# Gated scan layer, then an LSTM layer, with residual adds

A Trainium2 kernel in raw Bass, and a series of changes to it. Each change is traced through the code, then its result is given.

The tensor engine transposes the weights and `x` into `wT` and `xT`; then, for each batch, it forms three gate products per 128-row block, and the scalar, gpsimd and vector engines turn them into `hidden` by scans. The vector engine adds `hidden` into `xT`, after which the same `wh_parts` bytes are refilled with the recurrent weights as a float16 high and low part. The second layer runs over 8 chunks of 256 steps: input products go to `xw` as three bfloat16 parts, gpsimd copies four steps at a time into `xs`, and the tensor engine adds them and the recurrent products into two sets of PSUM banks. Per step the vector and scalar engines compute gates, cell and hidden state in the fixed orders `DVE_ORDER` and `ACT_ORDER`. All ordering between engines is by explicit semaphores, with the per-step ones counted back down every half block.

## The inputs

The reference program's inputs, by name, type and shape:

~~~text
x: float32 [2, 2048, 512]
cond_1024: float32 [2, 512]
L0_cond_W_f: float32 [512, 512]
L0_cond_b_f: float32 [512]
L0_cond_W_i: float32 [512, 512]
L0_cond_b_i: float32 [512]
L0_cond_W_h: float32 [512, 512]
L0_cond_b_h: float32 [512]
L1_cond_Wx: float32 [512, 2048]
L1_cond_Wh: float32 [512, 2048]
L1_cond_b: float32 [2048]
~~~

## The kernel

This version passes the check below.

~~~python
from contextlib import ExitStack
import concourse.bass as bass
from concourse import mybir
F32 = mybir.dt.float32
F16 = mybir.dt.float16
BF16 = mybir.dt.bfloat16
I32 = mybir.dt.int32
ALU = mybir.AluOpType
ACT = mybir.ActivationFunctionType
AX = mybir.AxisListType
RMAX = bass.bass_isa.ReduceOp.max
P = 128
BATCH, SEQ, D = 2, 2048, 512
NK = D // P
GATES = 4
NMG = NK * GATES
EPS = 1e-8
TC = 512
NTC = SEQ // TC
NW = 3
TILES = SEQ // P
XSLOTS = 8
CHUNK = 256
NCHUNK = SEQ // CHUNK
HALF = 4
BLOCK = 2 * HALF
NBLOCK = CHUNK // BLOCK
XW_STEP = GATES * BATCH
XW_PART = CHUNK * XW_STEP
XW_PAD = HALF * XW_STEP
NPART = 3
N_VEC = NW * NK + NMG + BATCH * NK
H_SCALE = 4096.0
G_COLS = 2 * BATCH
S_COLS = GATES * G_COLS
PE_ORDER = [(0, 0), (0, 1), (0, 2), (1, 0), (1, 1), (2, 0), (2, 1), (0, 3),
            (3, 0), (3, 1), (1, 2), (2, 2), (3, 2), (1, 3), (2, 3), (3, 3)]
DVE_ORDER = [("sum", 0), ("sum", 1), ("mul", 0), ("cell", 0), ("mul", 1), ("sum", 2), ("cell", 1),
             ("high", 0), ("h", 0), ("mul", 2), ("high", 1), ("low", 0), ("sum", 3), ("h", 1),
             ("cell", 2), ("low", 1), ("mul", 3), ("high", 2), ("h", 2), ("cell", 3), ("low", 2),
             ("high", 3), ("h", 3), ("low", 3)]
ACT_ORDER = [("cand", 0), ("sig", 0), ("cand", 1), ("sig", 1), ("tanh", 0), ("cand", 2),
             ("sig", 2), ("tanh", 1), ("cand", 3), ("sig", 3), ("tanh", 2), ("tanh", 3)]
LAST = {m: max(i for i, (_, mm) in enumerate(PE_ORDER) if mm == m) for m in range(NK)}
PE_DONE = sorted(range(NK), key=LAST.get)
def build(nc, x, cond, w_f, b_f, w_i, b_i, w_h, b_h, wx, wh, b1, out):
    ctx = ExitStack()
    with ctx:
        def sb(name, shape, dt):
            return ctx.enter_context(nc.sbuf_tensor(name, shape, dt))
        def sem(name):
            return ctx.enter_context(nc.semaphore(name))
        xT = sb("xT", [P, NK, BATCH, SEQ], F32)
        wx_sb = sb("wx_sb", [P, NK, GATES * D], F32)
        wh_parts = sb("wh_parts", [P, NK * NMG * 2 * P], F16)
        work = sb("work", [P, 12672], F32)
        small8 = sb("small8", [P, 2048], F32)
        pair_a = sb("pair_a", [P, 2, TC], F32)
        pair_b = sb("pair_b", [P, 2, TC], F32)
        rows8 = sb("rows8", [P, NK, D], F32)
        identf = sb("identf", [P, P], F32)
        identb = sb("identb", [P, P], BF16)
        vec_rows = sb("vec_rows", [N_VEC, P], F32)
        vecT = sb("vecT", [P, N_VEC], F32)
        bias1_scaled = sb("bias1_scaled", [P, GATES, NK], F32)
        scales = sb("scales", [P, 8], F32)
        h0_gates = sb("h0_gates", [P, NMG, BATCH], F32)
        biasT = vecT[:, 0:NW * NK].rearrange("p (w k) -> p w k", w=NW)
        bias1T = vecT[:, NW * NK:NW * NK + NMG].rearrange("p (g m) -> p g m", g=GATES)
        h0T = vecT[:, NW * NK + NMG:N_VEC].rearrange("p (b k) -> p b k", b=BATCH)
        wT = work[:, 0:NK * NW * D].rearrange("p (k w h) -> p k w h", k=NK, w=NW)
        ret = work[:, 6144:8192]
        new_info = work[:, 8192:10240]
        scaling = work[:, 10240:12288]
        hidden = wh_parts[:, :].bitcast(F32).rearrange("p (k t) -> p k t", k=NK)
        forget = small8[:, 0:2 * TC].rearrange("p (n t) -> p n t", n=2)
        inp = small8[:, 2 * TC:4 * TC].rearrange("p (n t) -> p n t", n=2)
        gate_sum, recip = pair_a[:, 0, :], pair_a[:, 1, :]
        forget_norm, input_norm = pair_b[:, 0, :], pair_b[:, 1, :]
        prefix = rows8[:, :, :].rearrange("p a b -> p (a b)")
        wh_f32 = wx_sb
        whp = wh_parts[:, :].rearrange("p (k n s j) -> p k n s j", k=NK, n=NMG, s=2)
        xw = work[:, :].bitcast(BF16)[:, 0:NK * NPART * (XW_PART + XW_PAD)]\
            .rearrange("p (m s c) -> p m s c", m=NK, s=NPART)
        hist = small8[:, :].rearrange("p (k b t) -> p k b t", k=NK, b=BATCH)
        h_parts = sb("h_parts", [P, 2, NK, G_COLS], F16)
        xs = sb("xs", [P, NK, NPART, XW_PAD], BF16)
        pre = sb("pre", [P, NK, XW_STEP], F32)
        gc = sb("gc", [P, NK, (GATES + 1) * BATCH], F32)
        uv = sb("uv", [P, NK, 2 * BATCH], F32)
        tanh_c = sb("tanh_c", [P, NK, BATCH], F32)
        h_half = sb("h_half", [P, 2, NK, BATCH, HALF], F32)
        scrap = sb("scrap", [P, 16], F32)
        ps = ctx.enter_context(nc.psum_tensor("ps", [P, 2, NK, 512], F32))
        ps8 = ps[:, :, :, :].rearrange("p s m c -> p (s m) c")
        consts = sem("consts")
        small_in = sem("small_in")
        w_in = [sem(f"w_in{w}") for w in range(NW)]
        x_in = [sem(f"x_in{s}") for s in range(BATCH * TILES // 4)]
        wh_in = sem("wh_in")
        wx_in = [sem(f"wx_in{k}") for k in range(NK)]
        vec_turned = sem("vec_turned")
        vec_ready = sem("vec_ready")
        turned = sem("turned")
        stored_act = sem("stored_act")
        stored_dve = sem("stored_dve")
        l0_products = sem("l0_products")
        l0_gates = sem("l0_gates")
        l0_recip = sem("l0_recip")
        l0_forget = sem("l0_forget")
        l0_ret = sem("l0_ret")
        l0_info = sem("l0_info")
        l0_step = sem("l0_step")
        l0_x1 = sem("l0_x1")
        wh_max = sem("wh_max")
        wh_max_all = sem("wh_max_all")
        scale_step = sem("scale_step")
        scales_ready = sem("scales_ready")
        wh_high = sem("wh_high")
        wh_low = sem("wh_low")
        h0_product = sem("h0_product")
        h0_ready = sem("h0_ready")
        state_zero = sem("state_zero")
        xw_product = sem("xw_product")
        xw_full = sem("xw_full")
        xw_step = sem("xw_step")
        xw_ready = sem("xw_ready")
        xs_first = sem("xs_first")
        first_added = sem("first_added")
        pool_passed = sem("pool_passed")
        y_ready = sem("y_ready")
        y_turned = sem("y_turned")
        y_rows = sem("y_rows")
        out_done = sem("out_done")
        pe_gates = [sem(f"pe_gates{s}") for s in range(2)]
        act_done = [sem(f"act_done{s}") for s in range(2)]
        dve_done = [sem(f"dve_done{s}") for s in range(2)]
        xs_added = [sem(f"xs_added{s}") for s in range(2)]
        pool_done = [sem(f"pool_done{s}") for s in range(2)]
        n_dve, n_act = len(DVE_ORDER), len(ACT_ORDER)
        def place(t):
            return (t % BLOCK) // HALF, t % HALF
        def wait_gates(eng, m, t):
            s, i = place(t)
            eng.wait_ge(pe_gates[s], i * NK + PE_DONE.index(m) + 1)
        def wait_act(eng, what, m, t):
            s, i = place(t)
            eng.wait_ge(act_done[s], i * n_act + ACT_ORDER.index((what, m)) + 1)
        def wait_dve(eng, what, m, t):
            s, i = place(t)
            eng.wait_ge(dve_done[s], i * n_dve + DVE_ORDER.index((what, m)) + 1)
        block = ctx.enter_context(nc.Block())
        @block.sync
        def _(sp):
            w_stage = wh_parts[:, :].bitcast(F32)[:, 0:NW * NK * D].rearrange("p (w c d) -> p w c d", w=NW, c=NK)
            for w, src in enumerate((w_f, w_i, w_h)):
                sp.dma_start(w_stage[:, w], src.rearrange("(c p) d -> p c d", p=P)).then_inc(w_in[w], 16)
            for n in range(BATCH * TILES // 4):
                b, q = divmod(n, TILES // 4)
                if n >= XSLOTS // 4:
                    sp.wait_ge(turned, NW * NK + 4 * (n - XSLOTS // 4 + 1))
                sp.dma_start(x_slots(work, n), x[b, q * 4 * P:(q + 1) * 4 * P, :]
                             .rearrange("(j p) d -> p j d", p=P)).then_inc(x_in[n], 16)
            sp.dma_start(wh_f32[:, :, :], wh.rearrange("(k p) n -> p k n", p=P)).then_inc(wh_in, 16)
            sp.wait_ge(h0_product, 1)
            for k in range(NK):
                sp.wait_ge(wh_low, k + 1)
                sp.dma_start(wx_sb[:, k, :], wx[k * P:(k + 1) * P, :]).then_inc(wx_in[k], 16)
            with sp.Fori(0, NCHUNK) as c:
                for q in range(4):
                    b, j = divmod(q, 2)
                    sp.wait_ge(y_rows, c * 4 + (q + 1))
                    sp.dma_start(out[b, bass.ds(c * CHUNK + j * P, P), :], rows8[:, q, :]).then_inc(out_done, 16)
            sp.wait_ge(out_done, NCHUNK * 4 * 16)
        @block.gpsimd
        def _(pool):
            pool.memset(identf[:, :], 0.0).then_inc(consts, 1)
            pool.memset(identb[:, :], 0.0).then_inc(consts, 1)
            pool.wait_ge(consts, 2)
            for ident in (identf, identb):
                pool.affine_select(out=ident[:, :], in_=ident[:, :], compare_op=ALU.not_equal, fill=1.0,
                                   base=0, pattern=[[-1, P]], channel_multiplier=1).then_inc(consts, 1)
            pool.wait_ge(wh_max, 1)
            pool.partition_all_reduce(scales[:, 1:2], scales[:, 0:1], P, RMAX).then_inc(wh_max_all, 1)
            with pool.Fori(0, BATCH) as b:
                for n in range(NK * NTC):
                    pool.wait_ge(l0_recip, b * (NK * NTC) + (n + 1))
                    pool.wait_ge(l0_ret, b * (NK * NTC) + n)
                    pool.tensor_tensor(forget_norm, forget[:, n % 2, :], recip, ALU.mult).then_inc(l0_forget, 1)
            with pool.Fori(0, NCHUNK) as c:
                pool.wait_ge(xw_ready, c * NMG + NMG)
                pool.sem_inc(pool_passed, 1)
                pool.tensor_copy(xs[:, :, :, :], xw[:, :, :, 0:XW_PAD]).then_inc(xs_first, 1)
                pool.wait_ge(first_added, c + 1)
                pool.wait_ge(y_turned, c * 4)
                pool.sem_inc(pool_passed, 1)
                with pool.Fori(0, NBLOCK) as blk:
                    for s in range(2):
                        pool.wait_ge(xs_added[1 - s], 1)
                        pool.tensor_copy(xs[:, :, :, :], xw[:, :, :, bass.ds(blk * (2 * XW_PAD) + (1 + s) * XW_PAD, XW_PAD)])\
                            .then_inc(pool_done[s], 1)
                        wait_dve(pool, "low", 3, s * HALF + HALF - 1)
                        pool.tensor_copy(hist[:, :, :, bass.ds(blk * BLOCK + s * HALF, HALF)],
                                         h_half[:, s]).then_inc(pool_done[s], 1)
        @block.scalar
        def _(act):
            for at, src in ((0, b_f), (NK, b_i), (2 * NK, b_h), (NW * NK, b1)):
                rows = src.shape[0] // P
                act.dma_start(vec_rows[at:at + rows, :], src.rearrange("(k p) -> k p", p=P)).then_inc(small_in, 16)
            act.dma_start(vec_rows[NW * NK + NMG:N_VEC, :], cond.rearrange("b (k p) -> (b k) p", p=P))\
               .then_inc(small_in, 16)
            for n in range(1, NW * NK + BATCH * TILES, 2):
                act.wait_ge(turned, n + 1)
                act.activation(turned_to(wT, xT, n), ps8[:, n % 8, :].rearrange("p (k t) -> p k t", k=NK),
                               ACT.Copy).then_inc(stored_act, 1)
            act.wait_ge(vec_turned, 1)
            act.activation(vecT[:, :], ps[:, 0, 0, 0:N_VEC], ACT.Copy).then_inc(vec_ready, 1)
            act.wait_ge(vec_ready, 1)
            with act.Fori(0, BATCH) as b:
                for n in range(NK * NTC):
                    m, q = divmod(n, NTC)
                    act.wait_ge(l0_products, b * (NK * NTC) + (n + 1))
                    if n >= 2:
                        act.wait_ge(l0_forget, b * (NK * NTC) + (n - 1))
                        act.wait_ge(l0_info, b * (NK * NTC) + (n - 1))
                    else:
                        act.wait_ge(l0_forget, b * (NK * NTC))
                        act.wait_ge(l0_info, b * (NK * NTC))
                    act.activation(forget[:, n % 2, :], ps[:, n % 2, 0, :], ACT.Sigmoid, bias=biasT[:, 0, m:m + 1])
                    act.activation(inp[:, n % 2, :], ps[:, n % 2, 1, :], ACT.Sigmoid, bias=biasT[:, 1, m:m + 1])\
                        .then_inc(l0_gates, 1)
                    act.wait_ge(l0_forget, b * (NK * NTC) + (n + 1))
                    if q == 0:
                        act.wait_ge(l0_x1, b * NK + m)
                    act.activation(ret[:, q * TC:(q + 1) * TC], forget_norm, ACT.Copy, bias=EPS).then_inc(l0_ret, 1)
            act.wait_ge(scales_ready, 1)
            act.wait_ge(xw_step, BATCH * NK)
            for k in range(NK):
                act.activation(whp[:, k, :, 0, :],
                               wh_f32[:, k, :].rearrange("p (n j) -> p n j", n=NMG),
                               ACT.Copy, scale=scales[:, 4:5]).then_inc(wh_high, 1)
            act.wait_ge(h0_product, 1)
            act.activation(h0_gates[:, :, :], ps[:, 0, 0, 0:NMG * BATCH].rearrange("p (n b) -> p n b", b=BATCH),
                           ACT.Copy, scale=scales[:, 5:6]).then_inc(h0_ready, 1)
            unscale = act.alloc_register("unscale")
            act.reg_load(unscale, scales[0:1, 6:7].bitcast(I32))
            act.wait_ge(state_zero, 2)
            with act.Fori(0, NCHUNK) as c:
                for n in range(NMG):
                    act.wait_ge(xw_product, c * NMG + (n + 1))
                    if n >= 2:
                        act.wait_ge(xw_ready, c * NMG + (n - 1))
                    act.activation(pair_a[:, n % 2, :], ps[:, 1, n % 4, :], ACT.Identity,
                                   bias=bias1_scaled[:, n % GATES, n // GATES:n // GATES + 1], scale=scales[:, 5:6]).then_inc(xw_full, 1)
                with act.Fori(0, NBLOCK) as blk:
                    for t in range(BLOCK):
                        done = act_done[place(t)[0]]
                        for what, m in ACT_ORDER:
                            if what == "cand":
                                wait_dve(act, "sum", m, t)
                                act.activation(gc[:, m, 6:8], pre[:, m, 6:8], ACT.Tanh, scale=unscale)\
                                    .then_inc(done, 1)
                            elif what == "sig":
                                act.activation(gc[:, m, 0:6], pre[:, m, 0:6], ACT.Sigmoid, scale=unscale)\
                                    .then_inc(done, 1)
                            else:
                                wait_dve(act, "cell", m, t)
                                act.activation(tanh_c[:, m, :], gc[:, m, 8:10], ACT.Tanh).then_inc(done, 1)
                act.wait_ge(out_done, c * (4 * 16))
                for q in range(4):
                    act.wait_ge(y_turned, c * 4 + (q + 1))
                    act.activation(rows8[:, q, :], ps[:, 0, q, :], ACT.Copy).then_inc(y_rows, 1)
        @block.vector
        def _(dve):
            for n in range(0, NW * NK + BATCH * TILES, 2):
                dve.wait_ge(turned, n + 1)
                dve.tensor_copy(turned_to(wT, xT, n), ps8[:, n % 8, :].rearrange("p (k t) -> p k t", k=NK))\
                    .then_inc(stored_dve, 1)
            dve.wait_ge(wh_in, 16)
            dve.tensor_reduce(scales[:, 0:1], wh_f32[:, :, :], axis=AX.XY, op=ALU.max,
                              apply_absolute_value=True).then_inc(wh_max, 1)
            dve.wait_ge(wh_max_all, 1)
            dve.tensor_scalar(scales[:, 2:3], scales[:, 1:2], 2.0 ** -46, 2.0 ** 100, ALU.max, ALU.min)\
                .then_inc(scale_step, 1)
            dve.wait_ge(scale_step, 1)
            dve.tensor_single_scalar(scales[:, 2:3].bitcast(I32), scales[:, 2:3].bitcast(I32), 0x7F800000,
                                     ALU.bitwise_and).then_inc(scale_step, 1)
            dve.wait_ge(scale_step, 2)
            dve.reciprocal(scales[:, 3:4], scales[:, 2:3]).then_inc(scale_step, 1)
            dve.wait_ge(scale_step, 3)
            dve.tensor_scalar(scales[:, 3:4], scales[:, 3:4], 1.5, None, ALU.mult).then_inc(scale_step, 1)
            dve.wait_ge(scale_step, 4)
            dve.tensor_single_scalar(scales[:, 3:4].bitcast(I32), scales[:, 3:4].bitcast(I32), 0x7F800000,
                                     ALU.bitwise_and).then_inc(scale_step, 1)
            dve.wait_ge(scale_step, 5)
            dve.tensor_scalar(scales[:, 4:5], scales[:, 3:4], 2.0 ** 14, None, ALU.mult).then_inc(scale_step, 1)
            dve.tensor_scalar(scales[:, 5:6], scales[:, 3:4], 2.0 ** 14 * H_SCALE, None, ALU.mult)\
                .then_inc(scale_step, 1)
            dve.tensor_scalar(scales[:, 6:7], scales[:, 2:3], 2.0 ** -14 / H_SCALE, None, ALU.mult)\
                .then_inc(scale_step, 1)
            dve.wait_ge(vec_ready, 1)
            dve.wait_ge(scale_step, 8)
            dve.tensor_scalar(bias1_scaled[:, :, :], bias1T, scales[:, 5:6], None, ALU.mult).then_inc(scales_ready, 1)
            per_tile, per_unit = 3, 4
            per_row = NK * (NTC * per_tile + per_unit)
            with dve.Fori(0, BATCH) as b:
                for m in range(NK):
                    first = m * (NTC * per_tile + per_unit)
                    for q in range(NTC):
                        n = m * NTC + q
                        base = first + q * per_tile
                        dve.wait_ge(l0_gates, b * (NK * NTC) + (n + 1))
                        dve.scalar_tensor_tensor(gate_sum, forget[:, n % 2, :], EPS, inp[:, n % 2, :],
                                                 ALU.add, ALU.add).then_inc(l0_step, 1)
                        dve.wait_ge(l0_step, b * per_row + (base + 1))
                        dve.wait_ge(l0_forget, b * (NK * NTC) + n)
                        dve.reciprocal(recip, gate_sum).then_inc(l0_recip, 1)
                        dve.wait_ge(l0_recip, b * (NK * NTC) + (n + 1))
                        dve.tensor_tensor(input_norm, inp[:, n % 2, :], recip, ALU.mult).then_inc(l0_step, 1)
                        dve.wait_ge(l0_step, b * per_row + (base + 2))
                        dve.scalar_tensor_tensor(new_info[:, q * TC:(q + 1) * TC], ps[:, n % 2, 2, :],
                                                 biasT[:, 2, m:m + 1], input_norm, ALU.add, ALU.mult)\
                            .then_inc(l0_info, 1)
                        dve.engine_nop().then_inc(l0_step, 1)
                    base = first + NTC * per_tile
                    dve.wait_ge(l0_ret, b * (NK * NTC) + (m + 1) * NTC)
                    dve.tensor_tensor_scan(scaling[:, ::-1], ret[:, ::-1], ret[:, ::-1], 1.0,
                                           ALU.mult, ALU.bypass).then_inc(l0_step, 1)
                    dve.tensor_tensor_scan(prefix, ret, ret, h0T[:, bass.ds(b, 1), m],
                                           ALU.mult, ALU.bypass).then_inc(l0_step, 1)
                    dve.wait_ge(l0_step, b * per_row + (base + 1))
                    dve.wait_ge(l0_info, b * (NK * NTC) + (m + 1) * NTC)
                    dve.tensor_tensor(scaling, scaling, new_info, ALU.mult).then_inc(l0_step, 1)
                    dve.wait_ge(l0_step, b * per_row + (base + 3))
                    dve.tensor_tensor_scan(hidden[:, m, :], scaling, scaling, 0.0, ALU.add, ALU.bypass)\
                        .then_inc(l0_step, 1)
                    dve.wait_ge(l0_step, b * per_row + (base + 4))
                    dve.tensor_tensor(hidden[:, m, :], hidden[:, m, :], prefix, ALU.add).then_inc(l0_x1, 1)
                dve.wait_ge(l0_products, b * (NK * NTC) + NK * NTC)
                dve.wait_ge(l0_x1, b * NK + NK)
                for m in range(NK):
                    dve.tensor_tensor(xT[:, m, bass.ds(b, 1), :].rearrange("p b t -> p (b t)"),
                                      xT[:, m, bass.ds(b, 1), :].rearrange("p b t -> p (b t)"),
                                      hidden[:, m, :], ALU.add).then_inc(xw_step, 1)
            for k in range(NK):
                dve.wait_ge(wh_high, k + 1)
                dve.scalar_tensor_tensor(whp[:, k, :, 1, :],
                                         wh_f32[:, k, :].rearrange("p (n j) -> p n j", n=NMG),
                                         scales[:, 4:5],
                                         whp[:, k, :, 0, :],
                                         ALU.mult, ALU.subtract).then_inc(wh_low, 1)
            dve.memset(h_parts[:, :, :, :], 0.0).then_inc(state_zero, 1)
            dve.memset(gc[:, :, :], 0.0).then_inc(state_zero, 1)
            dve.memset(xw[:, :, :, XW_PART:XW_PART + XW_PAD], 0.0).then_inc(scale_step, 1)
            dve.memset(scrap[:, 0:1], 0.0).then_inc(pe_gates[1], HALF * NK)
            dve.memset(scrap[:, 1:2], 0.0).then_inc(act_done[1], HALF * n_act)
            dve.memset(scrap[:, 2:3], 0.0).then_inc(xs_added[1], 1)
            dve.memset(scrap[:, 3:4], 0.0).then_inc(pool_done[1], 2)
            dve.memset(scrap[:, 4:5], 0.0).then_inc(dve_done[1], HALF * n_dve)
            dve.wait_ge(h0_ready, 1)
            with dve.Fori(0, NCHUNK) as c:
                for n in range(NMG):
                    m, g = divmod(n, GATES)
                    full = pair_a[:, n % 2, :]
                    rest = pair_b[:, n % 2, :]
                    steps = BATCH * NK + c * (NMG * 4) + n * 4
                    def part(i):
                        return xw[:, m, i, 0:XW_PART].rearrange("p (t g b) -> p g b t", g=GATES, b=BATCH)[:, g]
                    def bt(ap):
                        return ap.rearrange("p (b t) -> p b t", b=BATCH)
                    dve.wait_ge(xw_full, c * NMG + (n + 1))
                    dve.tensor_tensor(bt(full)[:, :, 0], bt(full)[:, :, 0], h0_gates[:, n, :], ALU.add)\
                        .then_inc(xw_step, 1)
                    dve.wait_ge(xw_step, steps + 1)
                    dve.tensor_copy(part(0), bt(full)).then_inc(xw_step, 1)
                    dve.wait_ge(xw_step, steps + 2)
                    dve.tensor_tensor(bt(rest), bt(full), part(0), ALU.subtract).then_inc(xw_step, 1)
                    dve.wait_ge(xw_step, steps + 3)
                    dve.tensor_copy(part(1), bt(rest)).then_inc(xw_step, 1)
                    dve.wait_ge(xw_step, steps + 4)
                    dve.tensor_tensor(part(2), bt(rest), part(1), ALU.subtract).then_inc(xw_ready, 1)
                dve.memset(h0_gates[:, :, :], 0.0).then_inc(scale_step, 1)
                with dve.Fori(0, NBLOCK) as blk:
                    for t in range(BLOCK):
                        s, i = place(t)
                        now = (t + 1) % 2
                        for what, m in DVE_ORDER:
                            if what == "sum":
                                wait_gates(dve, m, t)
                                ins = dve.tensor_reduce(
                                    pre[:, m, :].rearrange("p (g b) -> p g b", b=BATCH),
                                    ps[:, s, m, i * S_COLS:(i + 1) * S_COLS]
                                    .rearrange("p (g q b) -> p g b q", q=2, b=BATCH), axis=AX.X, op=ALU.add)
                            elif what == "mul":
                                wait_act(dve, "sig", m, t)
                                ins = dve.tensor_tensor(uv[:, m, :], gc[:, m, 0:4], gc[:, m, 6:10], ALU.mult)
                            elif what == "cell":
                                wait_dve(dve, "mul", m, t)
                                ins = dve.tensor_tensor(gc[:, m, 8:10], uv[:, m, 0:2], uv[:, m, 2:4], ALU.add)
                            elif what == "high":
                                wait_act(dve, "tanh", m, t)
                                ins = dve.scalar_tensor_tensor(h_parts[:, now, m, 0:2], gc[:, m, 4:6], H_SCALE,
                                                               tanh_c[:, m, :], ALU.mult, ALU.mult)
                            elif what == "h":
                                wait_act(dve, "tanh", m, t)
                                ins = dve.tensor_tensor(h_half[:, s, m, :, i], gc[:, m, 4:6], tanh_c[:, m, :],
                                                        ALU.mult)
                            else:
                                wait_dve(dve, "high", m, t)
                                wait_dve(dve, "h", m, t)
                                ins = dve.scalar_tensor_tensor(h_parts[:, now, m, 2:4], h_half[:, s, m, :, i], H_SCALE,
                                                               h_parts[:, now, m, 0:2], ALU.mult, ALU.subtract)
                            ins.then_inc(dve_done[s], 1)
                        if i == 1:
                            wait_act(dve, "sig", 0, t)
                            dve.wait_ge(pool_done[s], 1)
                            o = 1 - s
                            dve.memset(scrap[:, 8:9], 0.0).then_inc(pe_gates[o], -HALF * NK)
                            dve.memset(scrap[:, 9:10], 0.0).then_inc(act_done[o], -HALF * n_act)
                            dve.memset(scrap[:, 10:11], 0.0).then_inc(xs_added[o], -1)
                            dve.memset(scrap[:, 11:12], 0.0).then_inc(pool_done[o], -2)
                            dve.memset(scrap[:, 12:13], 0.0).then_inc(dve_done[o], -HALF * n_dve)
                dve.wait_ge(pool_done[1], 2)
                for k in range(NK):
                    ins = dve.tensor_tensor(hist[:, k], hist[:, k], xT[:, k, :, bass.ds(c * CHUNK, CHUNK)], ALU.add)
                ins.then_inc(y_ready, 1)
        @block.tensor
        def _(pe):
            pe.wait_ge(consts, 4)
            w_stage = wh_parts[:, :].bitcast(F32)[:, 0:NW * NK * D].rearrange("p (w c d) -> p w c d", w=NW, c=NK)
            for n in range(NW * NK + BATCH * TILES):
                if n < NW * NK:
                    w, h = divmod(n, NK)
                    if h == 0:
                        pe.wait_ge(w_in[w], 16)
                    src = w_stage[:, w, h, :]
                else:
                    j, q = divmod(n - NW * NK, 4)
                    if q == 0:
                        pe.wait_ge(x_in[j], 16)
                    src = x_slots(work, j)[:, q, :]
                if n >= 8:
                    if n % 2:
                        pe.wait_ge(stored_act, (n - 8) // 2 + 1)
                    else:
                        pe.wait_ge(stored_dve, (n - 8) // 2 + 1)
                for k in range(NK):
                    ins = pe.transpose(ps8[:, n % 8, k * P:(k + 1) * P], src[:, k * P:(k + 1) * P], identf[:, :])
                ins.then_inc(turned, 1)
            tiles = NW * NK + BATCH * TILES
            pe.wait_ge(stored_act, tiles // 2)
            pe.wait_ge(stored_dve, tiles // 2)
            pe.wait_ge(small_in, 5 * 16)
            pe.transpose(ps[:, 0, 0, 0:N_VEC], vec_rows[:, :], identf[0:N_VEC, 0:N_VEC]).then_inc(vec_turned, 1)
            pe.wait_ge(vec_ready, 1)
            with pe.Fori(0, BATCH) as b:
                for n in range(NK * NTC):
                    m, q = divmod(n, NTC)
                    if n >= 2:
                        pe.wait_ge(l0_info, b * (NK * NTC) + (n - 1))
                    else:
                        pe.wait_ge(l0_info, b * (NK * NTC))
                    for w in range(NW):
                        for k in range(NK):
                            ins = pe.matmul(ps[:, n % 2, w, :], wT[:, k, w, m * P:(m + 1) * P],
                                            xT[:, k, bass.ds(b, 1), q * TC:(q + 1) * TC].rearrange("p b t -> p (b t)"),
                                            start=(k == 0), stop=(k == NK - 1))
                    ins.then_inc(l0_products, 1)
            pe.wait_ge(l0_info, BATCH * NK * NTC)
            pe.wait_ge(wh_in, 16)
            for n in range(NMG):
                m, g = divmod(n, GATES)
                for k in range(NK):
                    ins = pe.matmul(ps[:, 0, 0, n * BATCH:(n + 1) * BATCH],
                                    wh_f32[:, k, g * D + m * P:g * D + (m + 1) * P], h0T[:, :, k],
                                    start=(k == 0), stop=(k == NK - 1))
            ins.then_inc(h0_product, 1)
            pe.wait_ge(wh_low, NK)
            pe.wait_ge(xw_step, BATCH * NK)
            pe.wait_ge(h0_ready, 1)
            pe.wait_ge(state_zero, 2)
            def add_inputs(s, m):
                into = ps[:, s, m, 0:HALF * S_COLS].rearrange("p (a q b) -> p a q b", q=2, b=BATCH)[:, :, 0, :]
                for i in range(NPART):
                    ins = pe.matmul(into, identb[:, :], xs[:, m, i, :], start=(i == 0), stop=True,
                                    skip_group_check=True)
                return ins
            for k in range(NK):
                pe.wait_ge(wx_in[k], 16)
            with pe.Fori(0, NCHUNK) as c:
                wait_dve(pe, "low", 3, -1)
                for n in range(NMG):
                    m, g = divmod(n, GATES)
                    if n >= 4:
                        pe.wait_ge(xw_full, c * NMG + (n - 3))
                    for k in range(NK):
                        ins = pe.matmul(ps[:, 1, n % 4, :], wx_sb[:, k, g * D + m * P:g * D + (m + 1) * P],
                                        xT[:, k, :, bass.ds(c * CHUNK, CHUNK)],
                                        start=(k == 0), stop=(k == NK - 1))
                    ins.then_inc(xw_product, 1)
                pe.wait_ge(xw_full, c * NMG + NMG)
                pe.wait_ge(y_rows, c * 4)
                pe.wait_ge(xs_first, c + 1)
                for m in range(NK):
                    ins = add_inputs(0, m)
                ins.then_inc(first_added, 1)
                with pe.Fori(0, NBLOCK) as blk:
                    for t in range(BLOCK):
                        s, i = place(t)
                        for m in ((), (0,), (1,), (2, 3))[i]:
                            if m == 0:
                                pe.wait_ge(pool_done[s], 1)
                            ins = add_inputs(1 - s, m)
                            if m == NK - 1:
                                ins.then_inc(xs_added[s], 1)
                        seen_k, seen_m = set(), set()
                        for at, (k, m) in enumerate(PE_ORDER):
                            if k not in seen_k:
                                wait_dve(pe, "low", k, t - 1)
                                seen_k.add(k)
                            if m not in seen_m:
                                if i:
                                    wait_dve(pe, "sum", m, t - 1)
                                seen_m.add(m)
                            for g in range(GATES):
                                col = i * S_COLS + g * G_COLS
                                for part in range(2):
                                    ins = pe.matmul(ps[:, s, m, col:col + G_COLS], whp[:, k, g * NK + m, part, :],
                                                    h_parts[:, t % 2, k, :], start=False, stop=(at == LAST[m]),
                                                    skip_group_check=True)
                            if at == LAST[m]:
                                ins.then_inc(pe_gates[s], 1)
                pe.wait_ge(y_ready, c + 1)
                for q in range(4):
                    b, j = divmod(q, 2)
                    for k in range(NK):
                        ins = pe.transpose(ps[:, 0, q, k * P:(k + 1) * P], hist[:, k, b, j * P:(j + 1) * P],
                                           identf[:, :])
                    ins.then_inc(y_turned, 1)
def x_slots(work, n):
    at = NK * NW * D + (n % (XSLOTS // 4)) * 4 * D
    return work[:, at:at + 4 * D].rearrange("p (j d) -> p j d", j=4)
def turned_to(wT, xT, n):
    if n < NW * NK:
        w, h = divmod(n, NK)
        return wT[:, :, w, h * P:(h + 1) * P]
    b, j = divmod(n - NW * NK, TILES)
    return xT[:, :, b, j * P:(j + 1) * P]
_INS = ['x', 'cond_1024', 'L0_cond_W_f', 'L0_cond_b_f', 'L0_cond_W_i', 'L0_cond_b_i', 'L0_cond_W_h', 'L0_cond_b_h',
        'L1_cond_Wx', 'L1_cond_Wh', 'L1_cond_b']
def kernel(**inputs):
    import numpy as _np
    import concourse.bacc as _bacc
    from concourse import mybir as _mybir
    from concourse.bass_utils import run_bass_kernel_spmd as _run
    nc = _bacc.Bacc("TRN2", target_bir_lowering=False, num_devices=1)
    arrays, args = {}, []
    for name in _INS:
        a = _np.ascontiguousarray(inputs[name])
        arrays[f"in_{name}_dram"] = a
        args.append(nc.dram_tensor(f"in_{name}_dram", a.shape, _mybir.dt.from_np(a.dtype), kind="ExternalInput").ap())
    y = nc.dram_tensor("out_dram", (BATCH, SEQ, D), _mybir.dt.float32, kind="ExternalOutput").ap()
    build(nc, *args, y)
    r = _run(nc, [arrays], core_ids=[0])
    return r.results[0]["out_dram"]
~~~

## The check

Each version is built for the chip and then run in the instruction-level simulator with its race detector on. The run must end, and the outputs must be finite and agree with the reference within bounds. A version can fail by a data race (a PSUM bank conflict among them), a semaphore race, a deadlock, NaN or inf, wrong values, a read of memory that it has not written, or a refusal by the build. The simulator fills memory that was never written with NaN and refuses most reads of bytes that still belong to an earlier tile.

## Change 1, to the kernel above

~~~diff
--- before.py
+++ after.py
@@ -234,7 +234,7 @@
                         act.wait_ge(l0_x1, b * NK + m)
                     act.activation(ret[:, q * TC:(q + 1) * TC], forget_norm, ACT.Copy, bias=EPS).then_inc(l0_ret, 1)
             act.wait_ge(scales_ready, 1)
-            act.wait_ge(xw_step, BATCH * NK)
+            act.wait_ge(l0_x1, BATCH * NK)
             for k in range(NK):
                 act.activation(whp[:, k, :, 0, :],
                                wh_f32[:, k, :].rearrange("p (n j) -> p n j", n=NMG),
~~~

Before writing the high parts of `whp`, the scalar engine now waits for `l0_x1` to reach `BATCH * NK` instead of `xw_step`. Two things are to be checked: whether every read of `hidden` by the adds into `xT` is finished before `whp` is written over the same `wh_parts` bytes, and whether `l0_x1` reaches `BATCH * NK` only after the last write of `hidden`.

`hidden` is `wh_parts` viewed as 32-bit floats, so `hidden[:, k, :]` and `whp[:, k]` are the same 8 KiB of each partition. The last reads of `hidden` are the four vector adds that end in `hidden[:, m, :], ALU.add).then_inc(xw_step, 1)`. In the second batch they start behind `dve.wait_ge(l0_x1, b * NK + NK)`, a count of 8. The scalar engine now waits for `l0_x1` at `BATCH * NK`, also 8, and `scales_ready` was raised ahead of the batch loop. One increment therefore releases both engines. The scalar engine writes `whp[:, 0, :, 0, :]` while the vector engine reads `hidden[:, 0, :]`, and no semaphore stands between the two.

The writes are covered. `l0_x1` is raised once per `m` and batch by the add of `prefix` into `hidden[:, m, :]`, eight times in all, so a count of 8 needs every one of them. The second batch's reads into `xT` follow that count, and the add for block 0 of the second batch races with the overwrite of its operand.

Verdict: it fails with a data race.

Result: the version failed with a data race.

~~~text
RaceCondition: Single-core race (core 0)
READ(wh_parts) without proper synchronization with prior op WRITE(wh_parts) which is Activation instruction #125, but this READ is only synchronized with Activation instructions through #124.
Prior Instruction I-510 : ACT Activation wait:S[l0_x1]>=8 out=[dt.float16@wh_parts_set:[[16384, 128], [256, 16], [1, 128]]] in=[dt.float32@wx_sb_set:[[8192, 128], [1, 2048]], 0, dt.float32@scales_set+4:[[8, 128], [1, 1]], 0] func=ActivationFunctionType.Copy  update:S[wh_high]++1
Current Instruction I-1217 : DVE TensorTensor out=[dt.float32@xT_set:R[DVE_tmp_1222][[16384, 128], [1, 2048]]] in=[dt.float32@xT_set:R[DVE_tmp_1222][[16384, 128], [1, 2048]], dt.float32@wh_parts_set:[[8192, 128], [1, 2048]]] op=AluOpType.add  update:S[xw_step]++1
~~~

## Change 2, to the kernel above

~~~diff
--- before.py
+++ after.py
@@ -127,7 +127,6 @@
         xw_ready = sem("xw_ready")
         xs_first = sem("xs_first")
         first_added = sem("first_added")
-        pool_passed = sem("pool_passed")
         y_ready = sem("y_ready")
         y_turned = sem("y_turned")
         y_rows = sem("y_rows")
@@ -189,11 +188,9 @@
                     pool.tensor_tensor(forget_norm, forget[:, n % 2, :], recip, ALU.mult).then_inc(l0_forget, 1)
             with pool.Fori(0, NCHUNK) as c:
                 pool.wait_ge(xw_ready, c * NMG + NMG)
-                pool.sem_inc(pool_passed, 1)
                 pool.tensor_copy(xs[:, :, :, :], xw[:, :, :, 0:XW_PAD]).then_inc(xs_first, 1)
                 pool.wait_ge(first_added, c + 1)
                 pool.wait_ge(y_turned, c * 4)
-                pool.sem_inc(pool_passed, 1)
                 with pool.Fori(0, NBLOCK) as blk:
                     for s in range(2):
                         pool.wait_ge(xs_added[1 - s], 1)
~~~

The semaphore `pool_passed` and the two `pool.sem_inc` calls that raised it are removed from the chunk loop on gpsimd. Two things are to be checked: whether no engine waits on `pool_passed`, and whether the remaining waits on `xw_ready`, `first_added` and `y_turned` by themselves hold back the copies into `xs` and `hist` until the bytes are ready and free.

In the chunk loop gpsimd waits on `xw_ready`, `first_added`, `y_turned`, `xs_added` and `dve_done`. The scalar engine waits on `xw_product`, `xw_ready`, `dve_done`, `out_done` and `y_turned`; the vector engine on `xw_full`, `xw_step`, `pe_gates`, `act_done`, `dve_done` and `pool_done`; the tensor engine on `dve_done`, `xw_full`, `y_rows`, `xs_first`, `pool_done` and `y_ready`; sync on `y_rows`. The value of `pool_passed` released none of them.

The first copy into `xs` waits for `xw_ready` at 16 per chunk, and each increment comes behind `xw_step` waits on parts 0 and 1, so `xw` is full. That count rests on `xw_product` through `xw_full`. The Trainium skill's page "TensorE: Matmul & The Clock Gate" says matmuls complete in program order, so the previous chunk's `add_inputs` have finished reading `xs`. The next copy waits for `first_added` at `c + 1`, raised by the last matmul of `add_inputs(0, 3)`. The copies into `hist` wait for `y_turned` at `c * 4`, four transpose groups per earlier chunk, and for all 96 vector steps of their half. Every copy stays ordered.

Verdict: it passes the check.

Result: the version passed the check.

## Change 3, on top of change 2

~~~diff
--- before.py
+++ after.py
@@ -231,7 +231,7 @@
                         act.wait_ge(l0_x1, b * NK + m)
                     act.activation(ret[:, q * TC:(q + 1) * TC], forget_norm, ACT.Copy, bias=EPS).then_inc(l0_ret, 1)
             act.wait_ge(scales_ready, 1)
-            act.wait_ge(xw_step, BATCH * NK)
+            act.wait_ge(l0_x1, BATCH * NK)
             for k in range(NK):
                 act.activation(whp[:, k, :, 0, :],
                                wh_f32[:, k, :].rearrange("p (n j) -> p n j", n=NMG),
~~~

The scalar engine's wait ahead of the `whp` high-part activations is moved from `xw_step` to `l0_x1`, with the count `BATCH * NK` kept. Two things are to be checked: whether `l0_x1` at that count covers all writes of `hidden` in both batches, and whether the vector engine's residual adds have finished reading `hidden` before the activations overwrite `wh_parts`.

`l0_x1` is raised by `dve.tensor_tensor(hidden[:, m, :], hidden[:, m, :], prefix, ALU.add).then_inc(l0_x1, 1)`, once per `m` in each batch, which makes 4 × 2 = 8. That add is the last write of `hidden[:, m, :]`, and a wait on `l0_step` puts it behind the scan that fills the row. A count of 8 needs all eight adds, so the writes of both batches are covered.

The residual adds of the second batch come after that count. For `b = 1` the vector engine passes `dve.wait_ge(l0_x1, b * NK + NK)` at 8, then reads `hidden[:, m, :]` for four values of `m` and raises `xw_step` after each. When `l0_x1` reaches 8, these four increments are still to come. The scalar engine needs that same 8 and `scales_ready`, which was raised before the batch loop.

`wh_parts` holds 32 KiB per partition, and `whp[:, 0]` is exactly the 8 KiB of `hidden[:, 0, :]`. The first activation writes there while the first add of the second batch reads it, unordered.

Verdict: it fails with a data race.

Result: the version failed with a data race.

~~~text
RaceCondition: Single-core race (core 0)
READ(wh_parts) without proper synchronization with prior op WRITE(wh_parts) which is Activation instruction #125, but this READ is only synchronized with Activation instructions through #124.
Prior Instruction I-508 : ACT Activation wait:S[l0_x1]>=8 out=[dt.float16@wh_parts_set:[[16384, 128], [256, 16], [1, 128]]] in=[dt.float32@wx_sb_set:[[8192, 128], [1, 2048]], 0, dt.float32@scales_set+4:[[8, 128], [1, 1]], 0] func=ActivationFunctionType.Copy  update:S[wh_high]++1
Current Instruction I-1215 : DVE TensorTensor out=[dt.float32@xT_set:R[DVE_tmp_1220][[16384, 128], [1, 2048]]] in=[dt.float32@xT_set:R[DVE_tmp_1220][[16384, 128], [1, 2048]], dt.float32@wh_parts_set:[[8192, 128], [1, 2048]]] op=AluOpType.add  update:S[xw_step]++1
~~~

## Change 4, to the kernel above

~~~diff
--- before.py
+++ after.py
@@ -525,7 +525,7 @@
                             for g in range(GATES):
                                 col = i * S_COLS + g * G_COLS
                                 for part in range(2):
-                                    ins = pe.matmul(ps[:, s, m, col:col + G_COLS], whp[:, k, g * NK + m, part, :],
+                                    ins = pe.matmul(ps[:, s, m, col:col + G_COLS], whp[:, k, m * GATES + g, part, :],
                                                     h_parts[:, t % 2, k, :], start=False, stop=(at == LAST[m]),
                                                     skip_group_check=True)
                             if at == LAST[m]:
~~~

The recurrent matmuls now take their weights from `whp` at index `m * GATES + g` instead of `g * NK + m`. Two things are to be checked: whether both parts stored in slot `m * GATES + g` are the columns of `wh_f32` for gate `g` and block `m`, and whether the gate at column `col` of `ps` matches the one `add_inputs` places there from `xs`.

The scalar engine writes slot `n` of `whp[:, k, :, 0, :]` from columns `n * 128` of `wh_f32[:, k, :]`, and the vector engine writes the low part of the same slot from the same columns. The columns run gate first, as `g * D + m * P` in the `h0_product` matmuls shows, so slot `n` is gate `n // 4`, block `n % 4`. Slot `m * GATES + g` is therefore gate `m`, block `g`, in both parts. Gate 1 of block 0 takes slot 1, which is gate 0 of block 1. Only the four slots with `g == m` are right; twelve of sixteen are exchanged.

`add_inputs` writes the first two columns of each of 16 groups of four per bank from `xs`, whose columns run (t g b). Group `i * 4 + g` starts at `i * S_COLS + g * G_COLS`, which is `col`, and holds gate `g` of block `m`. The input term is in its proper place, and where `g` and `m` differ a recurrent term of another gate and block is added to it.

`h_parts` starts at zero, so step 0 is unharmed. From step 1 on the state follows a permuted recurrent matrix, and the outputs are wrong.

Verdict: it gives wrong values.

Result: the version gave wrong values.

~~~text
output 0 (2, 2048, 512): relative error 6.620e-02 (under 2e-2 is asked for); farthest at (0, 440, 95): -0.5078464150428772 for -1.4109742641448975
~~~
